# A change to a kernel

A Trainium2 kernel in raw Bass. Each change is traced through the code before it is run; then its result is given, and at the end why.

## The inputs

The reference program's inputs, by name, type and shape:

~~~text
x: float32 [4, 256, 256]
ctx_1024: float32 [4, 256, 128]
g_xattn: float32 [1]
g_ffn: float32 [1]
L0_xattn_in_proj_w: float32 [256, 128]
L0_xattn_conv_w: float32 [256, 4]
L0_xattn_conv_b: float32 [256]
L0_xattn_x_proj_w: float32 [40, 256]
L0_xattn_dt_proj_w: float32 [256, 8]
L0_xattn_dt_proj_b: float32 [256]
L0_xattn_A_log: float32 [256, 16]
L0_xattn_D: float32 [256]
L0_ffn_w_gate: float32 [1024, 256]
L0_ffn_w_up: float32 [1024, 256]
L0_ffn_w_down: float32 [256, 1024]
~~~

## The kernel

This version passes the check below. Parts that the changes do not touch are left out, as marked.

~~~python
import math
from contextlib import ExitStack
import concourse.bass as bass
from concourse import mybir
F32 = mybir.dt.float32
BF16 = mybir.dt.bfloat16
ALU = mybir.AluOpType
ACT = mybir.ActivationFunctionType
AX = mybir.AxisListType
P = 128
B, L, E = 4, 256, 256
DM, DS, DR, DC = 128, 16, 8, 4
I = 1024
HALF = E // P
LC = L // P
NI = I // P
NB = 2
STEPS = DS // NB
DVE_DRIVES = 2
AHEAD = 4
RING = 4
STATES = 3
# ... lines 23 to 29 left out
class Chain:
    def __init__(self, sem, per_batch):
        self.sem, self.per_batch = sem, per_batch
    def begin(self, eng, batch):
        self.eng, self.base, self.count = eng, batch * self.per_batch, 0
        return self
    def __call__(self, ins):
        self.count += 1
        ins.then_inc(self.sem, 1)
        self.eng.wait_ge(self.sem, self.base + self.count)
    def end(self):
        assert self.count == self.per_batch, (self.count, self.per_batch)
def gated_ssm_ffn(nc, x, ctx_1024, g_xattn, g_ffn, in_proj_w, conv_w, conv_b, x_proj_w, dt_proj_w, dt_proj_b,
                  A_log, D, w_gate, w_up, w_down, ident, hadamard, out):
    stack = ExitStack()
    with stack:
        def sb(name, shape, dt=F32):
            return stack.enter_context(nc.sbuf_tensor(name, shape, dt))
        def sem(name):
            return stack.enter_context(nc.semaphore(name))
# ... lines 50 to 52 left out
        id32 = sb("id32", [P, P])
# ... lines 54 to 60 left out
        xpwT = sb("xpwT", [P, HALF, DT0 + DR])
# ... lines 62 to 83 left out
        szT = sb("szT", [P, LC, E])
        conv = sb("conv", [P, HALF, L])
        u = sb("u", [P, 3, HALF, L])
        bc3 = sb("bc3", [3 * 2 * DS, B, L], BF16)
        high = sb("high", [2 * 2 * DS, L], BF16)
        rest = sb("rest", [2 * 2 * DS, L])
# ... lines 90 to 93 left out
        spr = sb("spr", [P, HALF, L])
        spm = spa
# ... lines 96 to 104 stand in the diff
        st2 = sb("st2", [P, LC, 6])
        mv2 = sb("mv2", [P, LC, 2])
# ... lines 107 to 112 left out
        xn = sb("xn", [P, LC, E])
# ... lines 114 to 118 left out
        q = sb("q", [P, LC, E], BF16)
        qT = sb("qT", [P, HALF, L], BF16)
        wnat = sb("wnat", [P, 3, 2 * I])
# ... lines 122 to 127 stand in the diff
        wdn = sb("wdn", [P, 1])
        inter = wnat[:, 0].rearrange("p (t n) -> p t n", t=LC)
# ... lines 130 to 138 left out
        ot = sb("ot", [P, LC, E])
        BC, GP, UP = (stack.enter_context(nc.psum_tensor(n, [P, 2 * 512], F32)) for n in ("BC", "GP", "UP"))
        PB, PC = BC[:, 0:512], BC[:, 512:1024]
        PY = stack.enter_context(nc.psum_tensor("PY", [P, 512], F32))
        yg = PY[:].rearrange("p (c e) -> p c e", c=LC)
        X = stack.enter_context(nc.psum_tensor("X", [P, 512], F32))[:]
        bank4, bank5 = GP[:, 0:512], GP[:, 512:1024]
# ... lines 146 to 150 left out
        ld_consts, ld_ctx0, ld_inw, ld_taps, ld_small, ld_ctx, ld_x, ld_had, ld_gate = (
            sem(n) for n in ("ld_consts", "ld_ctx0", "ld_inw", "ld_taps", "ld_small", "ld_ctx", "ld_x", "ld_had",
                             "ld_gate"))
        ld_conv, ld_w = sem("ld_conv"), [sem(f"ld_w{i}") for i in range(3)]
        zeroed, consts, decay_zeroed = sem("zeroed"), sem("consts"), sem("decay_zeroed")
        pe_setup, act_setup, dve_setup = sem("pe_setup"), sem("act_setup"), sem("dve_setup")
        act_gate, dve_aneg, dve_consts = sem("act_gate"), sem("dve_aneg"), sem("dve_consts")
        dve_stat1, act_r1, dve_r1 = sem("dve_stat1"), sem("act_r1"), sem("dve_r1")
        wabs_done, pe_wsum, dve_winv, pool_wt, dve_wq, pe_wT, dve_wT = (
            sem(n) for n in ("wabs_done", "pe_wsum", "dve_winv", "pool_wt", "dve_wq", "pe_wT", "dve_wT"))
        act_tap, dve_conv, dve_drive = sem("act_tap"), sem("dve_conv"), sem("dve_drive")
        had_built, dve_fold, pool_fold_last = sem("had_built"), sem("dve_fold"), sem("pool_fold_last")
        pe_B, act_B, act_decay, pool_drive, dve_scan, pe_C, dve_prod, pe_acc = (
            sem(n) for n in ("pe_B", "act_B", "act_decay", "pool_drive", "dve_scan", "pe_C", "dve_prod", "pe_acc"))
        pe_xin, dve_inwk, act_conv, act_u, pe_xdbl, dve_split, act_dtlo, pe_draw = (
            sem(n) for n in ("pe_xin", "dve_inwk", "act_conv", "act_u", "pe_xdbl", "dve_split", "act_dtlo", "pe_draw"))
        act_spread, act_sp, delta_ready, du_ready, pool_zn, act_sz, pe_szT, act_szT, pe_y, dve_x2 = (
# ... lines 168 to 173 stand in the diff
            sem(n) for n in ("dve_stat2", "act_r2", "dve_q", "pe_qT", "dve_qT", "pe_gate", "pe_up", "act_sg", "dve_mul"))
        pool_fold, pe_tp, act_tp, pe_h, dve_sc, act_tq, dve_q2, pe_q2T, dve_q2T, pe_dn, dve_out = (
            sem(n) for n in ("pool_fold", "pe_tp", "act_tp", "pe_h", "dve_sc", "act_tq", "dve_q2", "pe_q2T", "dve_q2T",
                             "pe_dn", "dve_out"))
        stored = [sem(f"stored_{t}") for t in range(LC)]
        pool_front_link = Chain(sem("pool_front_link"), 4)
        dve_front_link = Chain(sem("dve_front_link"), 3)
        dve_once = sem("dve_once")
        act_r2_link = Chain(sem("act_r2_link"), 1)
        act_sp_link = Chain(sem("act_sp_link"), 1)
        pool_stage = sem("pool_stage")
        dve_split_link = Chain(sem("dve_split_link"), 1)
        dve_gs, dve_dq = sem("dve_gs"), sem("dve_dq")
        dve_ln_link = Chain(sem("dve_ln_link"), 6)
        dve_sc_link = Chain(sem("dve_sc_link"), 2)
# ... lines 189 to 194 stand in the diff
            return BC if (f, t) in ((B - 2, 1), (B - 1, 0)) else UP
        def q2_bank(f, t):
            return (bank4 if t == 0 else X) if f < B - 2 else (X if (f, t) == (B - 1, 1) else PY[:])
        def down_bank(f, t):
            return bank5 if f < B - 2 and t == 0 else q2_bank(f, t)
        def drives_before(m):
# ... lines 201 to 207 stand in the diff
            if part == 0:
                eng.wait_ge(act_sp, n + 1)
                link(ops.tensor_scalar(spm[:], spe[:], 1.0, 1.0, ALU.mult, ALU.add))
                link(ops.tensor_scalar(spm[:], spm[:], 1.0, -1.0, ALU.mult, ALU.add))
                link(ops.tensor_tensor(spm[:], spm[:], spe[:], ALU.subtract))
            if part == 1:
                eng.wait_ge(act_decay, STEPS * (n - 1))
                link(ops.tensor_tensor(spl[:], spl[:], spm[:], ALU.subtract))
                ops.tensor_tensor(delta[:, n % 2], spl[:], spr[:], ALU.add).then_inc(delta_ready, 1)
            if part == 2:
                du_of(n, eng, ops)
                link.end()
        def fold_last(t, eng, ops, cols, done):
            eng.wait_ge(dve_mul, LC * (B - 1) + t + 1)
            for i in range(FOLDS):
# ... lines 223 to 227 left out
                if i + 1 < FOLDS:
                    eng.wait_ge(done, FOLDS * t + i + 1)
        @block.sync
        def _(sp):
# ... lines 232 to 249 left out
            for b in range(B):
                for t in range(LC):
                    sp.wait_ge(dve_out, LC * b + t + 1)
# ... lines 253 to 256 left out
        def _(pe):
# ... lines 258 to 267 left out
            def setup_weights():
# ... lines 269 to 277 left out
                for k in range(DC):
                    for h in range(HALF):
                        last = nc.tensor.transpose(UP[:, E * k + P * h:E * k + P * (h + 1)], inwk[:, k, h], id32[:])
                last.then_inc(pe_setup, 1)
            def first_in_proj():
                pe.wait_ge(dve_setup, 2)
                for h in range(HALF):
                    last = nc.tensor.matmul(bank4[:, L * h:L * (h + 1)], inw0T[:, P * h:P * (h + 1)], ctxT[:, 0, :],
                                            start=True, stop=True)
                last.then_inc(pe_xin, 1)
            def setup_late():
                pe.wait_ge(ld_ctx, 16)
                pe.wait_ge(act_setup, 1)
                for b in range(1, B):
                    for c in range(LC):
                        at = (b - 1) * L + P * c
# ... lines 294 to 310 stand in the diff
                pe.wait_ge(act_high0, b + 1)
                if m >= 1:
# ... lines 313 to 315 left out
                for n in range(NB):
                    last = nc.tensor.matmul(PC[:, L * n:L * (n + 1)], row_pick(DS + NB * j + n), bc3[:, b, :],
                                            start=True, stop=True)
                last.then_inc(pe_C, 1)
            def row_pick(r):
                return sel[:, r:r + 1].to_broadcast([3 * 2 * DS, P])
            def accumulate(g):
                b, j = divmod(g, STEPS)
# ... lines 324 to 326 left out
                for h in range(HALF):
                    for n in range(NB):
                        for c in range(LC):
                            last = nc.tensor.matmul(PY[:, E * c + P * h:E * c + P * (h + 1)],
                                                    prod[:, g % RING, h, n, P * c:P * (c + 1)], id32[:],
# ... lines 332 to 334 left out
                if j == STEPS - 1:
                    pe.wait_ge(pool_diag, 1)
                    for h in range(HALF):
                        for c in range(LC):
                            last = nc.tensor.matmul(PY[:, E * c + P * h:E * c + P * (h + 1)],
# ... lines 340 to 343 left out
            def in_proj(n, halves=range(HALF)):
                if n == 1:
                    pe.wait_ge(act_setup, 4)
                    pe.wait_ge(dve_split, n)
# ... lines 348 to 354 stand in the diff
                    for d in range(DC):
                        last = nc.tensor.matmul(front_bank(n)[:, L * h + d:L * (h + 1)],
                                                inwT[:, DC - 1 - d, P * h:P * (h + 1)], ctxT[:, n, 0:L - d],
                                                start=(d == 0), stop=(d == DC - 1))
                if h == HALF - 1:
                    last.then_inc(pe_xin, 1)
            def x_dbl(n):
                pe.wait_ge(act_u, n + 1)
                if n == 0:
# ... lines 364 to 371 stand in the diff
                last.then_inc(pe_xdbl, 1)
            def dt_proj(n):
                pe.wait_ge(act_dtlo, n + 1)
                if n == 0:
                    pe.wait_ge(act_setup, 2)
# ... lines 377 to 382 stand in the diff
                last.then_inc(pe_draw, 1)
            def gate_T(k):
                pe.wait_ge(act_sz, k + 1)
                if k >= 1 and k + 1 < B:
                    pe.wait_ge(act_spread, k + 2)
                if k + 1 == B:
                    pe.wait_ge(dve_out, LC * (k - 2))
                for h in range(HALF):
                    for c in range(LC):
                        last = nc.tensor.transpose((bank5 if k == 0 else X)[:, E * c + P * h:E * c + P * (h + 1)],
                                                   sz[:, h, P * c:P * (c + 1)], id32[:])
                last.then_inc(pe_szT, 1)
            def tokens_T(f):
                pe.wait_ge(dve_q, f + 1)
                if f + 1 < B:
                    pe.wait_ge(act_szT, f + 2)
                else:
                    pe.wait_ge(dve_out, LC * (f - 1))
                for c in range(LC):
                    for h in range(HALF):
                        last = nc.tensor.transpose(X.bitcast(BF16)[:, L * h + P * c:L * h + P * (c + 1)],
                                                   q[:, c, P * h:P * (h + 1)], id16[:])
                last.then_inc(pe_qT, 1)
            def gate(f, t):
                pe.wait_ge(dve_qT, f + 1)
                if f == 0 and t == 0:
                    pe.wait_ge(dve_wT, 6)
                    pe.wait_ge(act_spread, 2)
                    pe.wait_ge(act_szT, 1)
                elif t == 0 and f < B - 1:
                    pe.wait_ge(dve_out, LC * (f - 1) + 1)
# ... lines 414 to 430 left out
            def inter_T(f, t):
# ... lines 432 to 439 left out
                for a in range(NI):
                    last = nc.tensor.transpose(GP[:, P * a:P * (a + 1)], src[:, t, P * a:P * (a + 1)], id32[:])
                last.then_inc(pe_tp, 1)
            def hadamard_mm(f, t):
                pe.wait_ge(act_tp, LC * f + t + 1)
# ... lines 445 to 451 stand in the diff
                elif f == B - 1:
                    pe.wait_ge(dve_mul, LC * f + 2)
                elif t == 0:
# ... lines 455 to 458 left out
                for a in range(NI):
                    if f < B - 1:
                        last = nc.tensor.matmul(dst[:, E * (a // 2):E * (a // 2 + 1)], hT[:, t, a, :],
                                                had2[:, a % 2].rearrange("p i c -> p (i c)"),
                                                start=(a % 2 == 0), stop=(a % 2 == 1))
                    else:
                        last = nc.tensor.matmul(dst[:, P * a:P * (a + 1)], hT[:, t, a, :], had2[:, 0, 0],
                                                start=True, stop=True)
                last.then_inc(pe_h, 1)
            def q2_T(f, t):
                pe.wait_ge(dve_q2, LC * f + t + 1)
                if f < B - 2 and t == 0:
# ... lines 471 to 478 stand in the diff
                    pe.wait_ge(dve_out, LC * f + t)
                else:
                    pe.wait_ge(dve_qT, B)
# ... lines 482 to 485 left out
            def down(f, t):
                pe.wait_ge(dve_q2T, LC * f + t + 1)
                for a in range(NI):
                    last = nc.tensor.matmul(down_bank(f, t)[:, 0:E], q2T[:, t, a, :], wdT[:, a, :],
                                            start=(a == 0), stop=(a == NI - 1))
                last.then_inc(pe_dn, 1)
# ... lines 492 to 495 left out
            def weight_T(i):
                m, part = divmod(i, 2)
                pe.wait_ge(dve_wq, m + 1)
                if i == 0:
                    pe.wait_ge(dve_winv, 1)
                if i >= 2:
                    pe.wait_ge(dve_wT, i - 1)
                bk = (bank7 if i % 2 == 0 else bank6).bitcast(BF16)
                for k in range(8):
                    if m < 2:
                        blk = wq[:, m].rearrange("p (a h c) -> p h a c", a=NI, h=HALF)[:, part, k, :]
                    else:
                        a, oh = 4 * part + k // 2, k % 2
                        blk = wq[:, m].rearrange("p (o a c) -> p o a c", o=HALF, a=NI)[:, oh, a, :]
                    last = nc.tensor.transpose(bk[:, P * k:P * (k + 1)], blk, id16[:])
                last.then_inc(pe_wT, 1)
            setup()
            first_in_proj()
            setup_weights()
# ... lines 515 to 529 stand in the diff
                for s in range(STEPS):
                    g = STEPS * k + s
                    if s == 2:
                        if old:
                            inter_T(p, 1)
                        if k == 0:
                            weight_sum()
                    if s == 3:
                        if new:
                            tokens_T(f)
                    if s == 5:
                        if new:
                            gate(f, 1)
                    if s == 6:
                        if k == 0:
                            weight_T(4)
                        if old:
                            down(p, 1)
# ... lines 548 to 558 stand in the diff
                    if s == 2:
                        if old:
# ... lines 561 to 569 stand in the diff
                            weight_T(2)
                    if s == 6:
                        if new:
                            up(f, 1)
# ... lines 574 to 579 stand in the diff
                    if s == 2:
                        if old:
                            down(p, 0)
                        if k == 0:
                            dt_proj(1)
                    if s == 3:
                        if front:
                            in_proj(n)
                        if k == 0:
                            weight_T(0)
                    if s == 4:
                        if k == 0:
                            weight_T(1)
                        if old:
                            q2_T(p, 1)
                    if s == 5:
                        if k == 0:
# ... lines 597 to 602 stand in the diff
                        if new:
                            inter_T(f, 0)
            p, f = B - 2, B - 1
            hadamard_mm(p, 0)
            inter_T(p, 1)
            tokens_T(f)
# ... lines 609 to 614 left out
            down(p, 0)
# ... lines 616 to 619 left out
            down(p, 1)
# ... lines 621 to 623 left out
            down(f, 0)
            down(f, 1)
        @block.scalar
        def _(act):
            def setup_loads():
                act.dma_start(id32[:], ident).then_inc(ld_consts, 16)
                act.dma_start(cw[:], conv_w.rearrange("(h p) k -> p h k", p=P)).then_inc(ld_taps, 16)
                act.dma_start(gates[:, 0:1], g_xattn.partition_broadcast(P)).then_inc(ld_gate, 16)
                act.dma_start(gates[:, 1:2], g_ffn.partition_broadcast(P)).then_inc(ld_gate, 16)
# ... lines 633 to 653 stand in the diff
                for h in range(HALF):
                    last = nc.scalar.activation(conv[:, h, :], X[:, L * h:L * (h + 1)], ACT.Identity, bias=cb[:, h:h + 1])
                last.then_inc(act_conv, 1)
            def silu_u(n):
                if n == 1:
                    act.wait_ge(pe_xin, n + 1)
                    for h in range(HALF):
                        last = nc.scalar.activation(u[:, n, h], bank4[:, L * h:L * (h + 1)], ACT.Silu, bias=cb[:, h:h + 1])
                    last.then_inc(act_u, 1)
                else:
                    act.wait_ge(act_conv, n - 1)
                    if n >= 3:
                        act.wait_ge(du_ready, n - 2)
                        act.wait_ge(pe_y, n - 2)
                    nc.scalar.activation(u[:, n % 3], conv[:], ACT.Silu, bias=zero_c[:]).then_inc(act_u, 1)
# ... lines 669 to 673 left out
            def high_pieces(n):
                act.wait_ge(pe_xdbl, n + 1)
                if n >= 1:
                    act.wait_ge(dve_split, n)
                nc.scalar.copy(high[:], front_bank(n)[0:2 * 2 * DS, 0:L]).then_inc(act_high, 1)
                nc.scalar.copy(bc3[4 * DS:6 * DS, n], front_bank(n)[4 * DS:6 * DS, 0:L]).then_inc(act_high0, 1)
            def dt_rows(n):
                act.wait_ge(pe_xdbl, n + 1)
                nc.scalar.copy(dtlo[DT0:DT0 + DR, :], front_bank(n)[DT0:DT0 + DR, 0:L]).then_inc(act_dtlo, 1)
            def softplus(n):
                link = act_sp_link.begin(act, n)
                act.wait_ge(pe_draw, n + 1)
                if n >= 1:
                    act.wait_ge(delta_ready, n)
                for h in range(HALF):
                    v = dt_bank(n)[:, L * h:L * (h + 1)]
                    nc.scalar.activation(spr[:, h], v, ACT.Relu, bias=dtb[:, h:h + 1])
                    last = nc.scalar.activation(spa[:, h], v, ACT.Abs, bias=dtb[:, h:h + 1])
                last.then_inc(act_spread, 1)
                act.wait_ge(act_spread, n + 1)
                link(nc.scalar.activation(spe[:], spa[:], ACT.Exp, bias=zero_c[:], scale=-1.0))
                nc.scalar.activation(spl[:], spe[:], ACT.Ln, bias=one_c[:]).then_inc(act_sp, 1)
                link.end()
# ... lines 697 to 723 left out
            def inter_out(f, t):
                act.wait_ge(pe_tp, LC * f + t + 1)
                nc.scalar.copy(hT[:, t].rearrange("p a c -> p (a c)"), GP[:]).then_inc(act_tp, 1)
# ... lines 727 to 742 left out
            for h in range(HALF):
                last = nc.scalar.activation(conv[:, h], bank4[:, L * h:L * (h + 1)], ACT.Identity, bias=cb[:, h:h + 1],
# ... lines 745 to 748 left out
            nc.scalar.copy(xpwT[:, :, 0:DT0].rearrange("p h (i k) -> p h i k", i=3),
                           xp[:, :, DR:DR + 2 * DS].unsqueeze(2).to_broadcast([P, HALF, 3, 2 * DS]))
            nc.scalar.copy(xpwT[:, :, DT0:DT0 + DR], xp[:, :, 0:DR]).then_inc(act_setup, 1)
            act.wait_ge(pe_setup, 4)
            nc.scalar.copy(dtwT[DT0:DT0 + DR, :], PB[DT0:DT0 + DR, 0:E]).then_inc(act_setup, 1)
            act.wait_ge(ld_gate, 16 * 3)
            nc.scalar.activation(tg[:], gates[:], ACT.Tanh, bias=zero_c[:]).then_inc(act_gate, 1)
            act.wait_ge(dve_conv, 2 * (DC - 1))
            nc.scalar.activation(u[:, 0], conv[:], ACT.Silu, bias=zero_c[:]).then_inc(act_u, 1)
            for_exp()
# ... lines 759 to 764 stand in the diff
            copy_B(0)
            act.wait_ge(pe_setup, 6)
            nc.scalar.copy(ctxT[:, 1:3], PC.rearrange("p (b l) -> p b l", b=2))
            nc.scalar.copy(ctxT[:, 3], PY[:, 0:L]).then_inc(act_setup, 1)
# ... lines 769 to 771 left out
            nc.scalar.activation(r1[:], ln1[:], ACT.Exp, bias=zero_c[:], scale=-0.5).then_inc(act_r1, 1)
# ... lines 773 to 780 stand in the diff
                old, new, front = p >= 0, f >= 0, n < B
                for s in range(STEPS):
                    g = STEPS * k + s
                    if s == 0:
                        if new:
                            rstd2(f)
# ... lines 787 to 792 stand in the diff
                        if k == 0:
                            dt_rows(1)
                            gate_out(0)
                        if new:
                            scale_tokens(f)
# ... lines 798 to 808 stand in the diff
                            for_silu()
                            silu_u(1)
                            silu_z(0)
                            for_exp()
                    if s == 1:
                        if old:
                            quant_down(p, 0)
                            inter_out(p, 1)
                        if k >= 1:
                            gate_out(k)
                    if s == 3:
                        if k == 0:
                            softplus(1)
# ... lines 822 to 827 stand in the diff
                            silu_gate(f, 0)
                            silu_gate(f, 1)
                        if front:
# ... lines 831 to 834 left out
                    if s == 5:
                        if front:
                            dt_rows(n)
                    if s == 7:
                        if new:
                            inter_out(f, 0)
                        if front:
                            softplus(n)
            p, f = B - 2, B - 1
            rstd2(f)
            for_silu()
            second_norm(f)
# ... lines 847 to 856 left out
        @block.gpsimd
# ... lines 858 to 871 stand in the diff
                if n >= 1:
                    pool.wait_ge(act_sz, n)
                for h in range(HALF):
                    i = HALF * n + h
                    last = nc.gpsimd.tensor_scalar(zn[:, h], xs[:, n, h], r1[:, i:i + 1], mr1[:, i:i + 1],
                                                   ALU.mult, ALU.add)
                last.then_inc(pool_zn, 1)
            def fold_tile(f, t, stage):
# ... lines 880 to 886 left out
                nc.gpsimd.tensor_tensor(dst[:, :, 0, :], src[:, :, 0, :], src[:, :, 1, :], ALU.add)
# ... lines 888 to 893 left out
            def build_hadamard():
# ... lines 895 to 898 left out
                nc.gpsimd.tensor_scalar(v[:, 3], had[:], -1.0, 1.0, ALU.mult, ALU.mult).then_inc(had_built, 1)
# ... lines 900 to 915 left out
            for k in range(B):
                p, f, n = k - 2, k - 1, k + 2
                old, new, front = p >= 0, f >= 0, n < B
                for s in range(STEPS):
# ... lines 920 to 955 left out
                    if s == 7:
                        if new:
# ... lines 958 to 962 left out
        def _(dve):
# ... lines 964 to 968 left out
            def newton(link, r, v, tmp):
# ... lines 970 to 986 stand in the diff
                        if d == 1:
# ... lines 988 to 990 left out
                        nc.vector.scalar_tensor_tensor(out=conv[:, h, d:L], in0=bank4[:, L * h:L * (h + 1) - d],
                                                       scalar=cw[:, h, DC - 1 - d:DC - d], in1=conv[:, h, d:L],
                                                       op0=ALU.mult, op1=ALU.add).then_inc(dve_conv, 1)
            def delta_on_vector(n):
                link = dve_front_link.begin(dve, n)
                dve.wait_ge(act_sp, n + 1)
                link(nc.vector.tensor_scalar(spm[:], spe[:], 1.0, None, ALU.add))
                link(nc.vector.scalar_tensor_tensor(out=spm[:], in0=spm[:], scalar=-1.0, in1=spe[:],
                                                    op0=ALU.add, op1=ALU.subtract))
                link(nc.vector.tensor_tensor(spl[:], spl[:], spm[:], ALU.subtract))
                nc.vector.tensor_tensor(delta[:, n], spl[:], spr[:], ALU.add).then_inc(delta_ready, 1)
                du_of(n, dve, nc.vector)
                link.end()
            def first_drive(m):
                dve.wait_ge(act_B, m + 1)
                dve.wait_ge(du_ready, 1)
                for h in range(HALF):
                    last = nc.vector.tensor_tensor(drive[:, m, h], du[:, 0, h, :].unsqueeze(1).to_broadcast([P, NB, L]),
# ... lines 1009 to 1015 stand in the diff
                nc.vector.tensor_tensor(
                    prod[:, g % RING].rearrange("p h n l -> p h (n l)"),
                    state[:, g % STATES].rearrange("p h n l -> p h (n l)"),
                    PC.unsqueeze(1).to_broadcast([P, HALF, NB * L]), ALU.mult).then_inc(dve_prod, 1)
            def split(n):
                link = dve_split_link.begin(dve, n)
                k = 2 * DS
                dve.wait_ge(act_high, n + 1)
                src = front_bank(n)
                nc.vector.tensor_tensor(bc3[0:2 * k, n], src[0:2 * k, 0:L], high[:], ALU.subtract)
                link(nc.vector.tensor_tensor(rest[k:2 * k], src[k:2 * k, 0:L], high[k:2 * k], ALU.subtract))
                nc.vector.tensor_tensor(bc3[k:2 * k, n], rest[k:2 * k], bc3[k:2 * k, n], ALU.subtract
                                        ).then_inc(dve_split, 1)
                link.end()
            def residual(f):
                dve.wait_ge(pe_y, f + 1)
                dve.wait_ge(act_szT, f + 1)
                nc.vector.tensor_tensor(yg, yg, szT[:], ALU.mult).then_inc(dve_yg, 1)
                dve.wait_ge(dve_yg, f + 1)
                nc.vector.tensor_tensor(x2[:, f % 2], yg, xs[:, f], ALU.add).then_inc(dve_x2, 1)
# ... lines 1036 to 1076 left out
            def tokens_out(f):
                dve.wait_ge(pe_qT, f + 1)
                nc.vector.tensor_scalar(qT[:], X.bitcast(BF16)[:, 0:HALF * L].rearrange("p (h l) -> p h l", h=HALF),
                                        -QB, None, ALU.max).then_inc(dve_qT, 1)
            def gate_times_up(f, t):
# ... lines 1082 to 1084 left out
                nc.vector.scalar_tensor_tensor(out=inter[:, t], in0=(GP, UP)[t][:], scalar=us[:, t:t + 1], in1=sg[:, t],
                                               op0=ALU.mult, op1=ALU.mult).then_inc(dve_mul, 1)
            def absmax2(f, t):
# ... lines 1088 to 1093 left out
                nc.vector.tensor_scalar(dq2[:, t:t + 1], a, wdn[:], None, ALU.mult).then_inc(dve_dq, 1)
# ... lines 1095 to 1102 left out
            def result(f, t):
# ... lines 1104 to 1107 left out
                nc.vector.scalar_tensor_tensor(out=ot[:, t], in0=down_bank(f, t)[:, 0:E], scalar=dq2[:, t:t + 1],
                                               in1=x2[:, f % 2, t], op0=ALU.mult, op1=ALU.add).then_inc(dve_out, 1)
# ... lines 1110 to 1146 left out
            nc.vector.tensor_copy(ctxT[:, 0], bank4[:, 0:L]).then_inc(dve_setup, 1)
            dve.wait_ge(pe_setup, 2)
            nc.vector.tensor_copy(inw0T, bank5[:, 0:E]).then_inc(dve_setup, 1)
            dve.wait_ge(ld_inw, 16)
            dve.wait_ge(ld_taps, 16)
            for k in range(DC):
                for h in range(HALF):
                    last = nc.vector.tensor_scalar(inwk[:, k, h], inw[:, h], cw[:, h, k:k + 1], None, ALU.mult)
# ... lines 1155 to 1159 left out
            dve.wait_ge(act_gate, 2)
            nc.vector.tensor_scalar(aneg[:], aneg[:], -1.0, None, ALU.mult).then_inc(dve_aneg, 1)
# ... lines 1162 to 1168 stand in the diff
            nc.vector.scalar_tensor_tensor(out=mr1[:], in0=mean1, scalar=-1.0, in1=r1[:],
                                           op0=ALU.mult, op1=ALU.mult).then_inc(dve_r1, 1)
            weight_abs(1)
            for k in range(B):
                p, f, n = k - 2, k - 1, k + 2
                old, new, front = p >= 0, f >= 0, n < B
                for s in range(STEPS):
                    g = STEPS * k + s
                    if s == 1:
                        if new:
                            stats2(f, dve_ln_link.begin(dve, f))
                    if s == 3:
# ... lines 1181 to 1193 stand in the diff
                    if s == 1:
                        if new:
                            second_rstd(f, dve_ln_link)
                    if s == 2:
                        if old:
                            round_down(p, 0)
                        if new:
                            token_scale(f, dve_ln_link)
                    if s == 3:
                        if k == 0:
                            weight_means()
                        if new:
                            round_tokens(f)
                        if old:
                            q2_out(p, 0)
                            absmax2(p, 1)
                    if s == 4:
                        if old:
                            result(p, 0)
# ... lines 1213 to 1219 stand in the diff
                            gate_times_up(f, 0)
                    if s == 7:
                        if k == 0:
                            weight_out(3)
                        if old:
                            result(p, 1)
                        if new:
# ... lines 1227 to 1233 stand in the diff
                        if k == 0:
                            weight_abs(2)
                    if s == 1:
                        if old:
                            absmax2(p, 0)
                    if s == 3:
                        if new:
# ... lines 1241 to 1304 left out
~~~

## The check

Each version is built for the chip and then run in the instruction-level simulator with its race detector on. The run must end, and the outputs must be finite and agree with the reference within bounds. A version can fail by a data race, a semaphore race, a deadlock, NaN or inf, wrong values, a read of memory that it has not written, or a refusal by the build. The simulator fills memory that was never written with NaN and refuses most reads of bytes that still belong to an earlier tile. The race detector takes semaphore waits and drains, with what follows from them, as order. Queue order serves between TensorE's matmuls and transposes, except in the row-tile case below; on another engine it does not order a compute instruction's write after an earlier compute instruction's read, whatever the distance. It also counts as data races, when nothing orders them, two engines on one PSUM bank and 32-partition quadrant, reads included; two matmuls from different row tiles of one tiling mode into one bank and quadrant; and two Pool instructions in which different Q7 cores both read or both write the same 16 partitions, the cores being counted from each operand's start partition. A wait on an engine's compute instruction covers its earlier compute instructions. Most reads of SBUF or PSUM bytes last written under another tensor's name are refused, padding included.

## Change 1, to the kernel above

~~~diff
--- before.py
+++ after.py
@@ -96,9 +96,11 @@
         delta = sb("delta", [P, 2, HALF, L])
         du = sb("du", [P, 2, HALF, L])
         diag = sb("diag", [P, HALF, P])
-        Bs = sb("Bs", [P, RING, NB, L])
+        Bs = sb("Bs", [P, DVE_DRIVES, NB, L])
+        BT = sb("BT", [P, 2, LC, DS])
+        duT = sb("duT", [P, 2, LC, E])
+        driveT = sb("driveT", [P, RING, LC, NB, E])
         decay = sb("decay", [P, RING, HALF, NB, L])
-        drive = sb("drive", [P, RING, HALF, NB, L])
         state = sb("state", [P, STATES, HALF, NB, L])
         prod = sb("prod", [P, RING, HALF, NB, L])
         x2 = sb("x2", [P, 2, LC, E])
@@ -122,6 +124,7 @@
         wq = sb("wq", [P, 3, 2 * I], BF16)
         wT = sb("wT", [P, 3, 2 * I], BF16)
         hT = sb("hT", [P, LC, NI, P])
+        drive = hT.rearrange("p t a c -> p (t a c)").rearrange("p (m h n l) -> p m h n l", m=DVE_DRIVES, h=HALF, n=NB)
         wsum = sb("wsum", [P, 3])
         wmean = sb("wmean", [P, 3])
         winv = sb("winv", [P, 3])
@@ -168,6 +171,8 @@
             sem(n) for n in ("act_spread", "act_sp", "delta_ready", "du_ready", "pool_zn", "act_sz", "pe_szT", "act_szT",
                              "pe_y", "dve_x2"))
         dve_yg = sem("dve_yg")
+        pe_drive, pe_BT, act_BT, pe_duT, act_duT = (
+            sem(n) for n in ("pe_drive", "pe_BT", "act_BT", "pe_duT", "act_duT"))
         act_high, act_high0, pool_diag = sem("act_high"), sem("act_high0"), sem("pool_diag")
         dve_r2, act_xn, dve_ainv, act_xr = (sem(n) for n in ("dve_r2", "act_xn", "dve_ainv", "act_xr"))
         dve_stat2, act_r2, dve_q, pe_qT, dve_qT, pe_gate, pe_up, act_sg, dve_mul = (
@@ -189,6 +194,10 @@
         block = stack.enter_context(nc.Block())
         def front_bank(n):
             return bank4 if n < 2 else X
+        def BT_part(n):
+            return front_bank(n)[:, L:L + LC * DS]
+        def duT_bank(n):
+            return bank4 if n == 1 else X
         def dt_bank(n):
             return bank5 if n == 0 else front_bank(n)
         def transform_bank(f, t):
@@ -201,7 +210,7 @@
             return m - DVE_DRIVES
         def du_of(n, eng, ops):
             if n >= 2:
-                eng.wait_ge(pool_drive, drives_before(STEPS * (n - 1)))
+                eng.wait_ge(pe_duT, n - 1)
             eng.wait_ge(delta_ready, n + 1)
             ops.tensor_tensor(du[:, n % 2], delta[:, n % 2], u[:, n % 3], ALU.mult).then_inc(du_ready, 1)
         def softplus_tail(n, eng, ops, link, part):
@@ -294,17 +303,47 @@
                         last = nc.tensor.transpose((PC if at < 512 else PY)[:, at % 512:at % 512 + P], ctxs[:, b, c], id32[:])
                 last.then_inc(pe_setup, 1)
             def B_rows(m):
-                b, j = divmod(m, STEPS)
-                pe.wait_ge(dve_split, b + 1)
-                pe.wait_ge(act_high0, b + 1)
+                pe.wait_ge(dve_split, 1)
+                pe.wait_ge(act_high0, 1)
                 if m >= 1:
                     pe.wait_ge(act_B, m)
                 else:
                     pe.wait_ge(act_setup, 2)
                 for n in range(NB):
-                    last = nc.tensor.matmul(PB[:, L * n:L * (n + 1)], row_pick(NB * j + n), bc3[:, b, :],
+                    last = nc.tensor.matmul(PB[:, L * n:L * (n + 1)], row_pick(NB * m + n), bc3[:, 0, :],
                                             start=True, stop=True)
                 last.then_inc(pe_B, 1)
+            def drive_rows(m, h):
+                pe.wait_ge(pool_drive, drives_before(m + 1))
+                if m > DVE_DRIVES or h > 0:
+                    pe.wait_ge(dve_scan, HALF * m + h - 1)
+                else:
+                    pe.wait_ge(act_B, DVE_DRIVES)
+                for n in range(NB):
+                    for c in range(LC):
+                        last = nc.tensor.transpose(PB[:, L * n + P * c:L * n + P * (c + 1)],
+                                                   driveT[:, m % RING, c, n, P * h:P * (h + 1)], id32[:])
+                last.then_inc(pe_drive, 1)
+            def B_T(n):
+                pe.wait_ge(act_u, n + 1)
+                for c in range(LC):
+                    for h in range(HALF):
+                        last = nc.tensor.matmul(BT_part(n)[:, DS * c:DS * (c + 1)], u[:, n % 3, h, P * c:P * (c + 1)],
+                                                xpwT[:, h, 0:DS], start=(h == 0), stop=(h == HALF - 1))
+                last.then_inc(pe_BT, 1)
+            def du_T(n):
+                pe.wait_ge(du_ready, n + 1)
+                if n == 1:
+                    pe.wait_ge(act_spread, 2)
+                elif n == 2:
+                    pe.wait_ge(act_conv, 2)
+                elif n == 3:
+                    pe.wait_ge(dve_qT, 2)
+                for h in range(HALF):
+                    for c in range(LC):
+                        last = nc.tensor.transpose(duT_bank(n)[:, E * c + P * h:E * c + P * (h + 1)],
+                                                   du[:, n % 2, h, P * c:P * (c + 1)], id32[:])
+                last.then_inc(pe_duT, 1)
             def C_rows(m):
                 b, j = divmod(m, STEPS)
                 pe.wait_ge(dve_split, b + 1)
@@ -348,7 +387,7 @@
                     pe.wait_ge(act_high0, n)
                     pe.wait_ge(act_dtlo, n)
                 elif n == 2:
-                    pass
+                    pe.wait_ge(act_duT, 1)
                 else:
                     pe.wait_ge(dve_qT, n - 2)
                 for h in halves:
@@ -364,8 +403,8 @@
                     pe.wait_ge(act_setup, 1)
                 if n >= 2:
                     pe.wait_ge(act_conv, n - 1)
-                if n >= 4:
-                    pe.wait_ge(dve_out, LC * (n - 3))
+                if n == 3:
+                    pe.wait_ge(act_duT, n)
                 for h in range(HALF):
                     last = nc.tensor.matmul(front_bank(n)[0:DT0 + DR, 0:L], xpwT[:, h, :], u[:, n % 3, h, :],
                                             start=(h == 0), stop=(h == HALF - 1))
@@ -377,6 +416,7 @@
                 else:
                     pe.wait_ge(dve_split, n + 1)
                     pe.wait_ge(act_high0, n + 1)
+                    pe.wait_ge(act_BT, n + 1)
                 for h in range(HALF):
                     last = nc.tensor.matmul(dt_bank(n)[:, L * h:L * (h + 1)], dtwT[DT0:DT0 + DR, P * h:P * (h + 1)],
                                             dtlo[DT0:DT0 + DR, :], start=True, stop=True)
@@ -445,7 +485,7 @@
                 if f == t == 0:
                     pe.wait_ge(had_built, 1)
                 if (f, t) == (B - 2, 1):
-                    pe.wait_ge(act_B, B * STEPS)
+                    pe.wait_ge(dve_scan, HALF * B * STEPS)
                     pe.wait_ge(dve_prod, B * STEPS)
                 elif (f, t) == (B - 1, 0):
                     pe.wait_ge(act_tq, LC * f)
@@ -471,8 +511,8 @@
                     pe.wait_ge(act_tp, LC * f + 2)
                 elif f < B - 2:
                     pe.wait_ge(dve_qT, f + 2)
-                    if f + 4 < B:
-                        pe.wait_ge(act_conv, f + 3)
+                    if f == 0:
+                        pe.wait_ge(act_duT, 4)
                 elif (f, t) == (B - 2, 0):
                     pe.wait_ge(dve_x2, B)
                 elif (f, t) != (B - 1, 1):
@@ -515,15 +555,13 @@
             pe.wait_ge(dve_consts, 1)
             x_dbl(0)
             dt_proj(0)
+            B_T(0)
             B_rows(0)
             setup_late()
             B_rows(1)
-            in_proj(1, [0])
-            B_rows(2)
-            in_proj(1, [1])
+            du_T(0)
             C_rows(0)
-            for m in range(3, AHEAD):
-                B_rows(m)
+            in_proj(1)
             for k in range(B):
                 p, f, n = k - 2, k - 1, k + 2
                 old, new, front = p >= 0, f >= 0, n < B
@@ -548,11 +586,12 @@
                     if s == 7:
                         if k == 0:
                             weight_T(5)
-                    if g + AHEAD < B * STEPS:
-                        B_rows(g + AHEAD)
+                    if DVE_DRIVES <= g + 1 < B * STEPS:
+                        drive_rows(g + 1, 1)
                     if s == 1:
                         if k == 0:
                             x_dbl(1)
+                            B_T(1)
                             gate_T(0)
                         if k >= 1:
                             gate_T(k)
@@ -561,9 +600,13 @@
                             q2_T(p, 0)
                             hadamard_mm(p, 1)
                     if s == 4:
+                        if 1 <= k < B - 1:
+                            du_T(k + 1)
                         if new:
                             gate(f, 0)
                     if s == 5:
+                        if k == 0:
+                            du_T(1)
                         if new:
                             up(f, 0)
                         if k == 0:
@@ -574,6 +617,8 @@
                     if g + 1 < B * STEPS:
                         C_rows(g + 1)
                     accumulate(g)
+                    if DVE_DRIVES <= g + 2 < B * STEPS:
+                        drive_rows(g + 2, 0)
                     if s == 0:
                         if old:
                             hadamard_mm(p, 0)
@@ -597,6 +642,7 @@
                             weight_T(3)
                         if front:
                             x_dbl(n)
+                            B_T(n)
                     if s == 7:
                         if front:
                             dt_proj(n)
@@ -633,21 +679,27 @@
                 act.dma_start(alog[:], A_log.rearrange("(h p) n -> p h n", p=P)).then_inc(ld_gate, 16)
             def copy_B(m):
                 act.wait_ge(pe_B, m + 1)
-                if RING <= m < RING + DVE_DRIVES:
-                    act.wait_ge(dve_drive, m - RING + 1)
-                elif m >= RING:
-                    act.wait_ge(pool_drive, drives_before(m - RING + 1))
-                nc.scalar.copy(Bs[:, m % RING], PB.rearrange("p (n l) -> p n l", n=NB)).then_inc(act_B, 1)
+                nc.scalar.copy(Bs[:, m], PB.rearrange("p (n l) -> p n l", n=NB)).then_inc(act_B, 1)
             def decays(m):
                 b, j = divmod(m, STEPS)
                 act.wait_ge(delta_ready, b + 1)
                 if m >= RING:
-                    act.wait_ge(dve_scan, m - RING + 1)
+                    act.wait_ge(dve_scan, HALF * (m - RING + 1))
                 for h in range(HALF):
                     for n in range(NB):
                         last = nc.scalar.activation(decay[:, m % RING, h, n, 1:L], delta[:, b % 2, h, 1:L], ACT.Exp,
                                                     bias=zero_c[:], scale=aneg[:, h, NB * j + n:NB * j + n + 1])
                 last.then_inc(act_decay, 1)
+            def copy_BT(n):
+                act.wait_ge(pe_BT, n + 1)
+                if n >= 2:
+                    act.wait_ge(pool_drive, drives_before(STEPS * (n - 1)))
+                nc.scalar.copy(BT[:, n % 2], BT_part(n).rearrange("p (c k) -> p c k", c=LC)).then_inc(act_BT, 1)
+            def copy_duT(n):
+                act.wait_ge(pe_duT, n + 1)
+                if n >= 2:
+                    act.wait_ge(pool_drive, drives_before(STEPS * (n - 1)))
+                nc.scalar.copy(duT[:, n % 2], duT_bank(n).rearrange("p (c e) -> p c e", c=LC)).then_inc(act_duT, 1)
             def conv_out(n):
                 act.wait_ge(pe_xin, n + 1)
                 act.wait_ge(act_u, n)
@@ -759,6 +811,7 @@
             nc.scalar.activation(aneg[:], alog[:], ACT.Exp, bias=zero_c[:]).then_inc(act_gate, 1)
             dt_rows(0)
             high_pieces(0)
+            copy_BT(0)
             act.wait_ge(pe_setup, 5)
             nc.scalar.copy(inwT[:].rearrange("p k e -> p (k e)"), UP[:]).then_inc(act_setup, 1)
             softplus(0)
@@ -773,8 +826,9 @@
             act.wait_ge(dve_aneg, 1)
             act.wait_ge(decay_zeroed, 1)
             decays(0)
+            copy_B(1)
+            copy_duT(0)
             for m in range(1, AHEAD):
-                copy_B(m)
                 decays(m)
             for k in range(B):
                 p, f, n = k - 2, k - 1, k + 2
@@ -787,6 +841,7 @@
                     if s == 1:
                         if k == 0:
                             high_pieces(1)
+                            copy_BT(1)
                         if new:
                             second_norm(f)
                     if s == 2:
@@ -798,11 +853,14 @@
                     if s == 3:
                         if old:
                             quant_down(p, 1)
+                    if s == 6:
+                        if k == 0:
+                            copy_duT(1)
                     if s == 7:
                         if front:
                             high_pieces(n)
+                            copy_BT(n)
                     if g + AHEAD < B * STEPS:
-                        copy_B(g + AHEAD)
                         decays(g + AHEAD)
                     if s == 0:
                         if k == 0:
@@ -822,6 +880,8 @@
                         if front:
                             conv_out(n)
                     if s == 4:
+                        if 1 <= k < B - 1:
+                            copy_duT(k + 1)
                         if new or k + 1 < B:
                             for_silu()
                         if new:
@@ -858,14 +918,14 @@
         def _(pool):
             def drives(m):
                 b, j = divmod(m, STEPS)
-                pool.wait_ge(act_B, m + 1)
-                pool.wait_ge(du_ready, b + 1)
-                if m >= RING:
-                    pool.wait_ge(dve_scan, m - RING + 1)
-                for h in range(HALF):
-                    last = nc.gpsimd.tensor_tensor(
-                        drive[:, m % RING, h], du[:, b % 2, h, :].unsqueeze(1).to_broadcast([P, NB, L]),
-                        Bs[:, m % RING], ALU.mult)
+                pool.wait_ge(act_BT, b + 1)
+                pool.wait_ge(act_duT, b + 1)
+                if m >= RING + DVE_DRIVES:
+                    pool.wait_ge(pe_drive, HALF * drives_before(m - RING + 1))
+                for c in range(LC):
+                    for n in range(NB):
+                        last = nc.gpsimd.tensor_scalar(driveT[:, m % RING, c, n], duT[:, b % 2, c],
+                                                       BT[:, b % 2, c, NB * j + n:NB * j + n + 1], 1.0, ALU.mult, ALU.mult)
                 last.then_inc(pool_drive, 1)
             def norm_z(n):
                 pool.wait_ge(dve_r1, 1)
@@ -970,17 +1030,19 @@
                 link(nc.vector.scalar_tensor_tensor(out=tmp, in0=r, scalar=-0.5, in1=v, op0=ALU.mult, op1=ALU.mult))
                 link(nc.vector.tensor_tensor(tmp, tmp, r, ALU.mult))
                 return nc.vector.scalar_tensor_tensor(out=r, in0=tmp, scalar=1.5, in1=r, op0=ALU.add, op1=ALU.mult)
-            def scan(g):
+            def scan(g, h):
                 dve.wait_ge(act_decay, g + 1)
                 if g < DVE_DRIVES:
                     dve.wait_ge(dve_drive, g + 1)
+                    force = drive[:, g, h].rearrange("p n l -> p (n l)")
                 else:
-                    dve.wait_ge(pool_drive, drives_before(g + 1))
+                    dve.wait_ge(pe_drive, HALF * drives_before(g) + h + 1)
+                    force = PB
                 if g >= STATES:
                     dve.wait_ge(dve_prod, g - STATES + 1)
                 nc.vector.tensor_tensor_scan(
-                    state[:, g % STATES].rearrange("p h n l -> p (h n l)"), decay[:, g % RING].rearrange("p h n l -> p (h n l)"),
-                    drive[:, g % RING].rearrange("p h n l -> p (h n l)"), 0.0, ALU.mult, ALU.add).then_inc(dve_scan, 1)
+                    state[:, g % STATES, h].rearrange("p n l -> p (n l)"), decay[:, g % RING, h].rearrange("p n l -> p (n l)"),
+                    force, 0.0, ALU.mult, ALU.add).then_inc(dve_scan, 1)
             def first_conv():
                 for d in range(1, DC):
                     for h in range(HALF):
@@ -1009,7 +1071,7 @@
                                                    Bs[:, m], ALU.mult)
                 last.then_inc(dve_drive, 1)
             def times_C(g):
-                dve.wait_ge(dve_scan, g + 1)
+                dve.wait_ge(dve_scan, HALF * (g + 1))
                 dve.wait_ge(pe_C, g + 1)
                 if g >= RING:
                     dve.wait_ge(pe_acc, g - RING + 1)
@@ -1162,7 +1224,8 @@
             first_norm()
             delta_on_vector(0)
             first_drive(0)
-            scan(0)
+            scan(0, 0)
+            scan(0, 1)
             first_drive(1)
             dve.wait_ge(act_r1, 2)
             link_once(newton(link_once, r1[:], ve1, nt1))
@@ -1181,13 +1244,18 @@
                         if k == 0:
                             split(1)
                     if s == 4:
+                        if k == 0:
+                            delta_on_vector(1)
                         if old:
                             round_down(p, 1)
                     if s == 6:
                         if old:
                             q2_out(p, 1)
                     if g + 1 < B * STEPS:
-                        scan(g + 1)
+                        scan(g + 1, 0)
+                    times_C(g)
+                    if g + 1 < B * STEPS:
+                        scan(g + 1, 1)
                     if s == 0:
                         if 1 <= k < B - 1:
                             split(k + 1)
@@ -1213,7 +1281,6 @@
                     if s == 5:
                         if k == 0:
                             weight_out(0)
-                            delta_on_vector(1)
                             weight_round(1)
                     if s == 6:
                         if new:
@@ -1227,7 +1294,6 @@
                             gate_times_up(f, 1)
                         if k == 0:
                             weight_out(5)
-                    times_C(g)
                     if s == 0:
                         if new:
                             residual(f)
~~~

### Trace

1. Hunks in order.
 - Buffers: `Bs` shrinks to 2 slots; `BT`, `duT`, `driveT` are new; the old `drive` goes and becomes a view of `hT`.
 - Semaphores `pe_drive, pe_BT, act_BT, pe_duT, act_duT`; helpers `BT_part` (columns 256:288 of bank4 or X) and `duT_bank`.
 - `du_of`: the wait for n >= 2 moves from `pool_drive` to `pe_duT`.
 - PE: `B_rows` serves m = 0, 1 only; `drive_rows(m, h)` transposes into PB; `B_T` and `du_T` are new.
 - PE waits: `in_proj`, `x_dbl`, `dt_proj`, `hadamard_mm`, `q2_T` change; the prologue and loop order change.
 - ACT: `copy_B` loses its slot waits; `decays` waits in half-scans; `copy_BT`, `copy_duT` are new.
 - Pool: `drives` becomes four `tensor_scalar` calls on `duT` with a `BT` scalar.
 - DVE: `scan(g, h)` reads PB for g >= 2; `times_C` waits `HALF * (g + 1)` and sits between the two half-scans; `delta_on_vector(1)` moves to s = 4.

2. Space and shape. Per partition: `Bs` -4096 B, `drive` -16384, `BT` +256, `duT` +4096, `driveT` +16384; the sum is +256 B, small. The view of `hT` holds 2·8·128 = 2048 elements, and 2·2·2·256 = 2048. `hT` is next written by `inter_out(0, 0)` at k = 1, s = 7, behind `pe_tp` of a tile that descends from earlier products, so scans 0 and 1 are long done. `first_drive` writes it under the `hT` name before those scans read it. This closes.

3. Operand rules. Pool reads `duT`, `BT` and writes `driveT`, all SBUF, with no PSUM operand. The scan reads `decay` from SBUF and PB from PSUM. The Trainium skill allows VectorE at most one tensor input from PSUM, and there is exactly one. Each transpose writes 128 fp32 columns within one bank. Legal.

4. Scan counts. `scan(g, h)` increments `dve_scan` once, so (0,0)=1, (0,1)=2, and in general (m,0) = 2m+1, (m,1) = 2m+2. `times_C(g)` waits `HALF * (g + 1)` = 2g+2, both halves. `decays(m)` waits 2(m-3), both halves of m-4. Both agree with this numbering.

5. `pe_drive` counts. `drive_rows(2,0)` gives 1, `(2,1)` gives 2, `(3,0)` gives 3. `scan(2,0)` waits 2·0+0+1 = 1; `scan(2,1)` waits 2; `scan(3,0)` waits 2·1+1 = 3. The read-after-write side closes.

6. The reverse side: does `drive_rows` wait until PB has been read? Its line is `pe.wait_ge(dve_scan, HALF * m + h - 1)`. PB has a single buffer, used by every half.
 - m = 2, h = 0: takes the else branch, `act_B` 2. Both copies out of PB are complete. Fine.
 - m = 2, h = 1: waits for 4+1-1 = 4, which is `scan(1,1)`. The data in PB is that of (2,0), read by `scan(2,0)`, number 5.
 - m = 3, h = 0: waits for 5, `scan(2,0)`. The data in PB is that of (2,1), read by `scan(2,1)`, number 6.
 - m = 16, h = 1: waits for 32; the reader `scan(16,0)` is number 33.
 - m = 31, h = 1: waits for 62; the reader is number 63.
 Every trip is one short.

7. Does another PE wait cover the gap? For (2,1): at g = 0 PE runs `C_rows(1)`, `accumulate(0)`, `drive_rows(2,0)`. The printed s == 0 blocks after that do nothing at k = 0, as `old` is false. At g = 1 comes `drive_rows(2,1)`, with `C_rows(2)` and `accumulate(1)` only behind it. Its other wait is `pool_drive >= drives_before(3)` = 1, which `drives(2)` meets without any scan. `scan(2,0)` itself waits on `drive_rows(2,0)`, so nothing earlier in PE order can imply it. On DVE, `scan(1,1)` belongs to g = 0 and `scan(2,0)` to g = 1; reaching 4 says nothing of 5. So the PE write of (2,1) into PB and the DVE read by `scan(2,0)` are unordered, in the same bytes.
 For (3,0): `accumulate(1)` comes before it, and its waits are left out. Even a wait for `dve_prod` 2 covers only `times_C(1)`, which DVE issues before `scan(2,1)`. Unordered too.

8. Does this also break values? If PE goes first, `scan(2,0)` takes the drive of half 1. That would be a wrong value, but the detector needs only the missing order, and the overlap comes on the first such trip.

9. `B_T` beside readers of its bank. Prologue PE order is `x_dbl(0)`, `dt_proj(0)`, `B_T(0)`. `B_T(0)` waits only for `act_u` 1 and writes bank4 columns 256:288 on all partitions. ACT runs `dt_rows(0)` and then `high_pieces(0)`, which reads `front_bank(0)[0:2 * 2 * DS, 0:L]` in bank4. `dt_proj(0)` waits for `act_dtlo` 1 and `act_setup` 2, printed before `high_pieces(0)`. No printed wait holds `B_T(0)` behind that read. The same is true of `x_dbl(n)` followed at once by `B_T(n)`: `dt_rows(n)` needs only `pe_xdbl`. The columns differ, but the Trainium skill says that a collision goes by bank and quadrant, so these are bank conflicts as well.

10. Could a deadlock come first?
 - `drives(6)` waits `pe_drive` 2·drives_before(3) = 2, met by `drive_rows(2, *)`. `drives(2)` needs `act_BT` 1 and `act_duT` 1, from `copy_BT(0)` and `copy_duT(0)`.
 - `du_T(0)` needs `du_ready` 1 from `delta_on_vector(0)`.
 - `delta_on_vector(1)` at s = 4 needs `softplus(1)` at ACT s = 3, then `dt_proj(1)` at PE s = 2, `copy_BT(1)` at ACT s = 1 and `B_T(1)` at PE s = 1. That in turn needs `silu_u(1)` at ACT s = 0. No cycle.
 - `du_T(1)` at s = 5 needs `du_ready` 2 and `act_spread` 2; `copy_duT(1)` follows at s = 6.
 The short waits in step 6 only loosen the order, so they cannot hang.

11. First reads. `BT`, `duT` and `driveT` are written whole (32, 512 and per-slot 1024 elements) before their consumers' counts are met. Overwriting a `driveT` slot at m = 6 needs `pe_drive` 2, both halves of m = 2. No unwritten read is found.

12. Weighing. The wait in `drive_rows` is one half-scan short on all its uses from (2,1) on, and for (2,1) and (3,0) no other printed wait covers it; that is certain on every schedule. The bank sharing of `B_T` and `high_pieces` stands earlier in the program and has the same class. Nothing points to a build refusal or a hang before them. The forecast is a data race on PSUM, in PB between PE transposes and DVE scans, with bank4 a second site.

Verdict before the run: it fails with a data race (chance of passing: 3 in 100).

### Result

The version failed with a data race.

~~~text
PsumBankConflict: PSUM bank conflict (core 0): PE WRITE(GP) and the earlier Activation READ(GP) both use PSUM bank 2, partitions 0-31, and nothing orders them: the earlier instruction is Activation instruction #15 and engine PE is only synchronized with Activation instructions through #14.
Prior Instruction I-1610 : ACT TensorCopy wait:S[pe_xdbl]>=1 out=[dt.bfloat16@high_set:[[256, 64], [1, 256]]] in=[dt.float32@GP_set:[[1024, 64], [1, 256]]]  update:S[act_high]++1
Current Instruction I-120 :  PE Matmult wait:S[act_u]>=1 out=[dt.float32@GP_set+256:[[1024, 128], [1, 16]]] in=[dt.float32@xpwT_set:[[208, 128], [1, 16]], dt.float32@u_set:[[1536, 128], [1, 128]]] start_tensor_calc=True stop_tensor_calc=False tile_size=(128, 128) tile_position=(0, 0) 
~~~

## Trying a fix

Step 9 found this fault: Activation #15 is the first copy in `high_pieces(0)`, PE knows only #14, and `B_T(0)` writes GP. `B_T` must precede `x_dbl`, and `copy_BT` must precede `act_high` or be ordered with `split` by a wait, else it meets `split`. Step 6's short count and cycles between `scan(g + 1, 1)` and `tokens_T`, `down` and `dt_proj` need mending too.

~~~diff
--- before.py
+++ after.py
@@ -317,5 +317,5 @@
                 pe.wait_ge(pool_drive, drives_before(m + 1))
                 if m > DVE_DRIVES or h > 0:
-                    pe.wait_ge(dve_scan, HALF * m + h - 1)
+                    pe.wait_ge(dve_scan, HALF * m + h)
                 else:
                     pe.wait_ge(act_B, DVE_DRIVES)
@@ -406,4 +406,5 @@
                 if n == 3:
                     pe.wait_ge(act_duT, n)
+                B_T(n)
                 for h in range(HALF):
                     last = nc.tensor.matmul(front_bank(n)[0:DT0 + DR, 0:L], xpwT[:, h, :], u[:, n % 3, h, :],
@@ -556,5 +557,4 @@
             x_dbl(0)
             dt_proj(0)
-            B_T(0)
             B_rows(0)
             setup_late()
@@ -568,4 +568,6 @@
                 for s in range(STEPS):
                     g = STEPS * k + s
+                    if DVE_DRIVES <= g + 1 < B * STEPS:
+                        drive_rows(g + 1, 1)
                     if s == 2:
                         if old:
@@ -587,10 +589,7 @@
                         if k == 0:
                             weight_T(5)
-                    if DVE_DRIVES <= g + 1 < B * STEPS:
-                        drive_rows(g + 1, 1)
                     if s == 1:
                         if k == 0:
                             x_dbl(1)
-                            B_T(1)
                             gate_T(0)
                         if k >= 1:
@@ -643,5 +642,4 @@
                         if front:
                             x_dbl(n)
-                            B_T(n)
                     if s == 7:
                         if front:
@@ -811,6 +809,6 @@
             nc.scalar.activation(aneg[:], alog[:], ACT.Exp, bias=zero_c[:]).then_inc(act_gate, 1)
             dt_rows(0)
+            copy_BT(0)
             high_pieces(0)
-            copy_BT(0)
             act.wait_ge(pe_setup, 5)
             nc.scalar.copy(inwT[:].rearrange("p k e -> p (k e)"), UP[:]).then_inc(act_setup, 1)
@@ -841,6 +839,6 @@
                     if s == 1:
                         if k == 0:
+                            copy_BT(1)
                             high_pieces(1)
-                            copy_BT(1)
                         if new:
                             second_norm(f)
@@ -859,6 +857,6 @@
                     if s == 7:
                         if front:
+                            copy_BT(n)
                             high_pieces(n)
-                            copy_BT(n)
                     if g + AHEAD < B * STEPS:
                         decays(g + AHEAD)
@@ -1238,4 +1236,6 @@
                 for s in range(STEPS):
                     g = STEPS * k + s
+                    if g > 0:
+                        scan(g, 1)
                     if s == 1:
                         if new:
@@ -1255,6 +1255,4 @@
                         scan(g + 1, 0)
                     times_C(g)
-                    if g + 1 < B * STEPS:
-                        scan(g + 1, 1)
                     if s == 0:
                         if 1 <= k < B - 1:
~~~

All PE writes of the front bank now precede `pe_xdbl`, and `copy_BT` ends before `act_high` releases `split`. `HALF * m + h` names the last reader of PB. The second half-scan now opens the next DVE step, after `round_tokens`, `q2_out` and `split`, and `drive_rows(g + 1, 1)` opens the PE step, so the printed cycles go. Scan numbers and space stay the same. The risk is a hang through left-out weight or pool lines, or an unprinted bank user. Chance of passing: 66 in 100.

The patched version failed with a data race.

~~~text
PsumBankConflict: PSUM bank conflict (core 0): Activation READ(GP) and the earlier PE WRITE(GP) both use PSUM bank 2, partitions 0-31, and nothing orders them: the earlier instruction is PE instruction #74 and engine Activation is only synchronized with PE instructions through #72. Two engines may not access one 2048-byte PSUM bank within the same 32-partition quadrant at the same time, reads included and whether or not their bytes overlap (here partitions 0-103 on PE and 0-127 on Activation): the bank is one single-ported RAM per partition and the hardware does not arbitrate. On trn2 the NEFF runs to completion and NRT reports TRAINIUM_NC_ERROR_TYPE_PSUM_COLLISION (NRT_EXEC_COMPLETED_WITH_ERR, code 1004), a colliding read can return corrupted data and a colliding Activation or DVE write is mostly dropped; measured for every pairing of a PE write, an Activation read or write and a DVE read or write in one block, clean across quadrants and across banks. Order the two with a semaphore wait, or put them on different banks. (neuron-cc's scheduler fences such pairs, in a pass concourse do
~~~

### A second try, on top of the first

The first fault is gone and another shows, which the first patch brought in: its cause held, but it fell short. The earlier instruction is PE #74, a write of GP on partitions 0-103, the `DT0 + DR` rows of `x_dbl`. Activation reads partitions 0-127, which is `copy_BT`, and knows PE only through #72, the end of `B_T`. With `B_T(n)` now ahead of the two `x_dbl` matmuls, `act.wait_ge(pe_BT, n + 1)` no longer covers all writes of the bank. For n = 0, `dt_rows(0)` already waits for `pe_xdbl`, so the pair is likely that of n = 1, where `copy_BT(1)` comes before `dt_rows(1)`. The message is cut after that. A repair can hold `copy_BT` until `pe_xdbl` as well; that wait inside `copy_BT` serves every batch.

~~~diff
--- before.py
+++ after.py
@@ -691,4 +691,5 @@
             def copy_BT(n):
                 act.wait_ge(pe_BT, n + 1)
+                act.wait_ge(pe_xdbl, n + 1)
                 if n >= 2:
                     act.wait_ge(pool_drive, drives_before(STEPS * (n - 1)))
~~~

The wait covers the last `x_dbl` matmul, and PE issues it directly after `B_T` with nothing to wait for in between, so it cannot hang. The next PE write of that bank, in `dt_proj`, waits for `act_BT`, and `split` still waits for `act_high`. No count or space changes. What remains is a later fault that this early one hid: a bank pair in a left-out line or a hang through left-out weight, fold or softplus calls. Chance of passing: 68 in 100.

The patched version passed the check.

The run bears out the order of `copy_BT` behind `x_dbl`. It cures the fault; the patched version was not run on a chip. No run tested alone the new PB count or the moved half-scans. "All PE writes of the front bank now precede `pe_xdbl`" is false: `dt_proj(1)` writes bank4 later. After `copy_BT(0)` the next bank4 writer is `in_proj(1)`, held by `act_setup` 4. The first try's "`B_T` must precede `x_dbl`" is too strong: a later `B_T` that waits for the bank's readers is ordered too, if its place in PE's order closes no cycle. That form was not run. Given up: `scan(g + 1, 1)` ahead of DVE's step-g blocks.

## Why change 1 failed

The deciding rule is in the Trainium skill's page on PSUM: two engines on one bank and quadrant need an order, and disjoint columns do not help. Before the change the read by `high_pieces(0)` was already there, but bank4's next PE writer, `in_proj(1)`, waited for `act_high0`.

The second message follows from the same rule. A wait that covers the producer of the columns read does not cover a later matmul into the same bank, so either the reader waits for that later matmul too, or the later matmul waits for the reader. Before the change `pe_xdbl` marked that writer.

A chip would be harmed whenever the two accesses overlap in time: that page measures `PSUM_COLLISION` for every pairing of different engines on one bank and quadrant, with mostly wrong data for the reader.

The trace in hindsight. The forecast had the class right. Step 9 decided it, naming the exact pair, though step 12 led with PB and called bank4 "a second site"; the run stopped at bank4. Step 9 did not pair `copy_BT` with `split`, which `act_high` releases onto the same bank.

Step 6 is false in "Every trip is one short": (2,0) takes the `act_B` branch and is safe; from (2,1) on the shortfall of one holds. That fault is real in the code but was not run alone; the patched version waits `HALF * m + h`, which gives 5 for (2,1) and 6 for (3,0), exactly the reader's number. For (3,0) step 7 leans on left-out waits in `accumulate`.

Step 10 followed only a few chains of k = 0, and step 12 asked only for a hang before the races, so neither found a printed cycle that comes later. `dt_proj(2)` waits for `dve_split` 3, `split(2)` follows `scan(9, 1)`, that scan waits for `drive_rows(9, 1)`, and PE issues this only after `dt_proj(2)`. The first run stopped too early to show it; the patched version avoids it by moving the half-scan.

To carry over. When a matmul is added to a PSUM bank whose semaphore for an earlier result has already been raised, list every engine that this semaphore releases onto the bank, whatever its columns, and find the wait that orders each before or after the new write. When the order of two writers is swapped, check that each reader of the bank waits for the later one, or that the later one waits for the reader. When one buffer is refilled per half-step, match each refill's wait to the count of its last reader, and follow both engines' issue orders through a later trip for a cycle.
